# A change to a kernel

A Trainium2 kernel in raw Bass for eight cores. Each change is traced through the code before it is run; then its result is given, and at the end why.

## The inputs

From the reference program:

~~~python
kernel_name = 'mk_decoder_postln_d2_seqx_r4_b2f7f0'
~~~

The reference program's inputs, by name, type and shape, before any split over the cores:

~~~text
x: float32 [2, 1024, 256]
ctx_1024: float32 [2, 77, 256]
fside_1x16xSxS2_0: float32 [1, 16, 1024, 77]
mask_Bx1xSxS2_ik1: int32 [2, 1, 1024, 77]
L0_attn_gamma_h: float32 [256]
L0_attn_wq_h: float32 [256, 512]
L0_attn_wkv_h: float32 [256, 1024]
L0_attn_wo_h: float32 [512, 256]
L0_attn_ln_g: float32 [256]
L0_attn_ln_b: float32 [256]
L0_attn_wqkv_l: float32 [256, 1536]
L0_attn_wo_l: float32 [512, 256]
L0_attn_rt_q: float32 [256]
L0_attn_rt_kv: float32 [256]
L0_xattn_Wq: float32 [256, 256]
L0_xattn_bq: float32 [256]
L0_xattn_Wk: float32 [256, 256]
L0_xattn_bk: float32 [256]
L0_xattn_Wv: float32 [256, 256]
L0_xattn_bv: float32 [256]
L0_xattn_Wo: float32 [256, 256]
L0_ffn_fast_b: float32 [16, 16]
L0_ffn_w_fc: float32 [1024, 256]
L0_ffn_w_proj: float32 [256, 1024]
L0_ffn_u: float32 [1024, 16]
L0_ffn_v: float32 [16, 256]
L0_ffn_gate: float32 []
L1_attn_qkv_w: float32 [768, 256]
L1_attn_temperature: float32 [16, 1, 1]
L1_attn_proj_w: float32 [256, 256]
L1_attn_proj_b: float32 [256]
L1_xattn_w_out: float32 [256, 256]
L1_ffn_v_first: float32 [4, 512, 256]
L1_ffn_capital_shares: float32 [3]
L1_ffn_ln1_w: float32 [256]
L1_ffn_ln1_b: float32 [256]
L1_ffn_ln2_w: float32 [256]
L1_ffn_ln2_b: float32 [256]
L1_ffn_Wr: float32 [256, 256]
L1_ffn_Wv: float32 [256, 256]
L1_ffn_Wo: float32 [256, 256]
L1_ffn_Ws: float32 [256, 256]
L1_ffn_K_rwkv: float32 [2, 256, 1024]
L1_ffn_V_rwkv: float32 [2, 1024, 256]
L1_ffn_conf_rwkv: float32 [2, 256]
L1_ffn_W1: float32 [256, 256]
L1_ffn_W2: float32 [256, 256]
L1_ffn_W3: float32 [256, 256]
L1_ffn_conf_trans: float32 [256]
L1_ffn_w_diff: float32 [256]
L1_ffn_W_aff: float32 [256, 3]
L1_ffn_W_bridge: float32 [256, 256]
~~~

## The kernel

This version passes the check below. Parts that the changes do not touch are left out, as marked.

~~~python
from contextlib import ExitStack
import concourse.bass as bass
from concourse import mybir
F32 = mybir.dt.float32
FR = mybir.dt.float32r
BF16 = mybir.dt.bfloat16
I32 = mybir.dt.int32
ALU = mybir.AluOpType
ACT = mybir.ActivationFunctionType
AXX = mybir.AxisListType.X
P = 128
B, N, D = 2, 1024, 256
T = N // P
U = T // 2
DC = D // P
NC = 512
NH = N // NC
CORES = 8
CPB = CORES // B
NO = N // CPB
TO = NO // P
PAD = 64
NP = N + 2 * PAD
H0, DH = 8, 64
PAIRS = H0 * DH // P
NSEL = 256
KEYS = 256
H, DK = 16, 16
WIN = 64
S2 = 77
HG = 4
HID = 1024
HT = HID // P
RANK = 16
LRK = 96
WP = PAIRS * (T + 2)
WD = WP // 2
# ... lines 38 to 49 stand in the diff
NEG = -1.0e30
EPS = 1.0e-5
FIRST_CONSTS = 4
MASK_CONSTS = 6
CONSTS = 19
ONCE = 10
A_NORM = 4 * U + 1
B_NORM = 4 * U + 3
B_RESID = 4 * U + 5
C_NORM = 4 * U + 6
D_NORM = 4 * U + 8
class Ring:
    def __init__(self, name, banks, full, free):
        self.name, self.banks, self.full, self.free = name, banks, full, free
    def bank(self, k):
        return self.banks[k % len(self.banks)]
def decoder(nc, a, out):
    ctx = ExitStack()
    with ctx:
        def sb(name, cols, dt=F32, parts=P):
            return ctx.enter_context(nc.sbuf_tensor(name, [parts] + list(cols), dt))
        def sem(name):
            return ctx.enter_context(nc.semaphore(name))
        X = sb("X", [T, D])
        with ExitStack() as space:
            OHT = space.enter_context(nc.sbuf_tensor("OHT", [P, NSEL // P, N], FR))
        XN = sb("XN", [T, D])
        XT = sb("XT", [2, DC, NP], FR)
        XO = sb("XO", [TO, D])
        XOT = sb("XOT", [DC, NO])
        quarter = sb("quarter", [U])
        xw = sb("xw", [4, DC, D])
        xw0 = sb("xw0", [2, DC, D], FR)
        sc2 = sb("sc2", [D])
        kblk0 = sb("kblk0", [DC, 8, S2])
        vpad0 = sb("vpad0", [H, 32])
        ctxT = sb("ctxT", [DC, S2])
        ctxV = sb("ctxV", [D], parts=S2)
        ident = sb("ident", [P])
        identb = sb("identb", [P], BF16)
        ones = sb("ones", [P])
# ... lines 91 to 140 left out
        W2P = overlay("W2P", 22016, [HT, D])
        W1P = overlay("W1P", 24064, [DC, HID])
        uW = overlay("uW", 18944, [HT, LRK])
# ... lines 144 to 146 left out
        SQ = overlay("SQ", 0, [NH, 2, HT, NC])
        krwL = overlay("krwL", 11888, [2, DC, HID])
        vrwH = overlay("vrwH", 20480, [2, HT, D])
        vrwL = overlay("vrwL", 24576, [2, HT, D])
        heH = overlay("heH", 0, [2, HT, NO])
        heL = overlay("heL", 4096, [2, HT, NO])
# ... lines 153 to 192 left out
        W2T, W1T = r(22016, HT, D), r(24064, DC, HID)
        sum1, sum2, sc1 = r(12288, HID), r(33280, D), r(12288, HID)
        above1, above2 = r(0, HID), r(26624, HT // 2, D)
        lr_v, lr_fb, lr_u = r(17408, D, parts=RANK), r(17664, RANK, parts=RANK), r(17920, HID, parts=RANK)
        lr_us, lr_z = r(21120, HT, RANK), r(21248, DC, RANK)
        sc1c, inv1c = r(21280, HT), r(21288, HT)
# ... lines 199 to 204 left out
        Y = r(29696, 2, D)
        KT = r(0, HG, N)
        QT = r(4096, HG, NO)
        KQ = XN[:].rearrange("p t d -> p (t d)").rearrange("p (s h c) -> p s h c", s=4, h=H)
        V32 = r(16384, T, H, 32)
        Pb = r(20480, PB_SLOTS, 2, 2, NO)
        OTp = r(26624, HG, NO)
        OS = r(28672, NO)
        RC = r(29184, NO)
        junkf = r(30720, 2, D)
        wqkv1 = r(31232, DC, 3 * D)
        projp = r(32768, 4, D)
        kblk1 = r(10656, DC, 8, S2)
        vpad1 = r(30208, H, 32, parts=S2)
        w_out = r(5120, DC, D)
        biasb = r(8192, TO, H, S2)
        SC = r(2256, TO, H, S2)
        PTx = r(20480, 2, H, P, parts=S2)
        oT1 = r(28672, DC, NO)
        RT = r(29184, TO, DC, P)
        RX = r(30720, TO, H, DK)
        XP = r(29696, TO, D)
        w7 = r(16384, 7, DC, D)
        Krw = r(11888, 2, DC, HID)
        Vrw = r(24576, 2, HT, D)
        SG = r(8192, DC, NO)
        G = r(9216, DC, NO)
        ST = r(10240, DC, NO)
        TT = r(11264, DC, NO)
        SS2 = r(33792, DC, NO)
        hx = r(30720, 4, NC)
        sqx = r(32768, 2, NC)
        krwH = XT[:].rearrange("p i c n -> p (i c n)")[:, 0:2 * DC * HID].rearrange("p (x c n) -> p x c n", x=2, c=DC)
        PS = ctx.enter_context(nc.psum_tensor("PS", [P, 8, 512], F32))
        bk = [PS[:, i, :] for i in range(8)]
        def ring(name, banks):
            return Ring(name, banks, sem(f"{name}_full"), sem(f"{name}_free"))
        A = ring("act_bank", [bk[i] for i in (0, 1, 2, 3)])
        V = ring("dve_bank", [bk[i] for i in (4, 5, 6, 7)])
        SR = ring("score_bank", [PS[:, i:i + 2, :] for i in (4, 6)])
        TR = ring("probT_bank", [bk[i] for i in (1, 2)])
# ... lines 246 to 252 stand in the diff
        PJ = ring("proj_bank", [PS[:, 4:6, 0:D]])
        ld_xT = sem("ld_xT")
        ld_wqkv = [sem(f"ld_wpart{j}") for j in range(3)]
        xhi_ready = sem("xhi_ready")
        ld_ctx = sem("ld_ctx")
        ld_wheavy = sem("ld_wheavy")
        ld_mask = sem("ld_mask")
        ld_w1 = sem("ld_w1")
        ld_wqkv1 = sem("ld_wqkv1")
        ld_wout = sem("ld_wout")
        ld_w7 = sem("ld_w7")
        ld_krw, ld_vrw = sem("ld_krw"), sem("ld_vrw")
        krw_high, krw_split = sem("krw_high"), sem("krw_split")
        vrw_high, vrw_split = sem("vrw_high"), sem("vrw_split")
        xos_high, xos_split = sem("xos_high"), sem("xos_split")
        st_out = sem("st_out")
        xt_ready = sem("xt_ready")
        xth_ready = sem("xth_ready")
        ot_low = sem("ot_low")
        kq_zero = sem("kq_zero")
        wo_high = sem("wo_high")
        wo_split = sem("wo_split")
        hoh_ready = sem("hoh_ready")
        qh_ready = sem("qh_ready")
        kb_ready = sem("kb_ready")
        kb_split = sem("kb_split")
        abs_sum = sem("abs_sum")
        wqkv_high = sem("wqkv_high")
        wqkv_split = sem("wqkv_split")
        xw0_split = sem("xw0_split")
        pt_used = sem("pt_used")
        ld_low = sem("ld_low")
        ternary_ready = sem("ternary_ready")
        w_step = sem("w_step")
        lr_zero = sem("lr_zero")
        lr_ready = sem("lr_ready")
        us_ready = sem("us_ready")
        z_high = sem("z_high")
        wkv1_split = sem("wkv1_split")
        sqh_ready = sem("sqh_ready")
        ve_ready = sem("ve_ready")
# ... lines 294 to 336 left out
        ss_ready = sem("ss_ready")
        block = ctx.enter_context(nc.Block())
        class Eng:
            def __init__(self, e):
                self.e, self.n, self.k = e, {}, 0
            def step(self):
                self.k += 1
                return 1
            def steps(self):
                return self.k
            def job(self, q):
                return self.n.get(q.name, 0)
            def bank(self, q):
                return q.bank(self.job(q) - 1)
            def take(self, q):
                self.n[q.name] = self.job(q) + 1
                return self.job(q)
            def claim(self, q):
                self.n[q.name] = self.job(q) + 1
                return self.job(q) > len(q.banks)
            def space(self, q):
                return self.job(q) - len(q.banks)
            def total(self, q, k=None):
                return self.job(q) if k is None else k
        def turn_ring(k):
            return MX if 2 <= k < 6 else V
        def heads(buf, i):
            return buf[:, D * i:D * i + D].rearrange("p (h d) -> p h d", h=H)
        @block.tensor
        def _(pe):
            mm = pe.matmul
            pe.wait_ge(const_ready, FIRST_CONSTS)
            g = Eng(pe)
            xn = [0]
            def accumulate(dst, pairs, first=True, last=True):
                for i, (lhsT, rhs) in enumerate(pairs):
                    ins = mm(dst, lhsT, rhs, start=(first and i == 0), stop=(last and i == len(pairs) - 1))
                return ins
            def split3(wide, moving):
                return [(wide(0), moving(0)), (wide(0), moving(1)), (wide(1), moving(0))]
# ... lines 377 to 385 stand in the diff
                xn[0] += 1
                pe.wait_ge(xn_ready, xn[0])
                for c in range(DC):
                    for j in range(2):
                        ins = pe.transpose(s[:, 256 * c + P * j:256 * c + P * j + P],
                                           src[:, 2 * u + j, P * c:P * c + P], ident[:])
                ins.then_inc(q.full, 1)
            def turn(u, src, q=V, spins=0):
                s = claim_turn(q)
                spin(spins, s)
                turn_into(s, u, src, q)
            def await_turned():
                pe.wait_ge(V.free, g.total(V, marks["turn"][-1]))
            def turn_own(src):
                if g.claim(A):
                    pe.wait_ge(A.free, g.space(A))
                s = g.bank(A)
                for c in range(DC):
                    for j in range(TO):
                        ins = pe.transpose(s[:, NO * c + P * j:NO * c + P * j + P], src[:, j, P * c:P * c + P], ident[:])
                ins.then_inc(A.full, 1)
            def turn_tiles(src, ready, spins=0):
                for j in range(TO):
                    if g.claim(A):
                        pe.wait_ge(A.free, g.space(A))
                    s = g.bank(A)
                    if j == 0:
                        spin(spins, s)
                    pe.wait_ge(xn_ready, ready + j)
                    for c in range(DC):
                        ins = pe.transpose(s[:, P * c:P * c + P], src[:, j, P * c:P * c + P], ident[:])
                    ins.then_inc(A.full, 1)
                    mark("tile", A)
            def xo(c, t):
                return XOT[:, c, P * t:P * t + P]
            def xt(i, c, t):
                return XT[:, i, c, PAD + P * t:PAD + P * t + P]
            def xh(i, c, n):
                return XT[:, i, c, PAD + NC * n:PAD + NC * n + NC]
            def project(w, rhs):
# ... lines 426 to 442 left out
            turn(0, XN, A)
            turn(1, XN, A)
# ... lines 445 to 447 left out
            turn(2, XN, A)
            columns_of(0)
            turn(3, XN, A)
# ... lines 451 to 471 left out
            banks = []
            for k in range(4):
# ... lines 474 to 476 left out
                banks.append(s)
            pe.wait_ge(xs_split, 1)
            for t in range(T):
                pe.wait_ge(oh_ready, (t + 1))
                for k in range(2):
                    for c in range(DC):
                        for i in range(2):
                            ins = mm(banks[2 * k + c][:, 0:NSEL], XS[:, i, t, P * c:P * c + P], OH[:, t % 4, k],
# ... lines 485 to 549 left out
            def probs(k):
# ... lines 551 to 554 left out
                if k == WP - 4:
                    spin(9, s)
# ... lines 557 to 587 left out
            for k in range(-LEAD, WD):
                if k == WD - 1:
                    project_context()
                if k + LEAD == 2:
                    spin(7, bk[3])
# ... lines 593 to 602 left out
            if g.claim(A):
                pe.wait_ge(A.free, g.space(A))
            s = g.bank(A)
            for h in range(2):
                ins = accumulate(s[:, D * h:D * h + D], [(hqT[:, p, P * h:P * h + P], wo_h[:, p]) for p in range(PAIRS)])
            ins.then_inc(A.full, 1)
            mark("ho", A)
            def low_rank_columns():
                pe.wait_ge(ld_low, 48)
                if g.claim(A):
                    pe.wait_ge(A.free, g.space(A))
                s = g.bank(A)
                for m in range(HT):
                    pe.transpose(s[:, m:m + 1], sc1[0:1, P * m:P * m + P], ident[0:1, 0:1])
                    pe.transpose(s[:, RANK * (m + 1):RANK * (m + 2)], lr_u[:, P * m:P * m + P], ident[0:RANK, 0:RANK])
                for c in range(DC):
                    ins = mm(s[:, 160 + RANK * c:160 + RANK * (c + 1)], lr_v[:, P * c:P * c + P], lr_fb, start=True, stop=True)
                ins.then_inc(A.full, 1)
                mark("lr", A)
            pe.wait_ge(ot_low, T)
            pe.wait_ge(wo_split, PAIRS)
            for u in range(U):
                if u == U - 1:
                    low_rank_columns()
                    turn(0, X)
                    turned = claim_turn(V)
                if g.claim(V):
                    pe.wait_ge(V.free, g.space(V))
                s = g.bank(V)
                for j in range(2):
                    t = 2 * u + j
                    if t == T - 1:
                        turn_into(turned, 1, X, V)
                    accumulate(s[:, D * j:D * j + D],
                               [pair for p in range(PAIRS) for pair in split3(
                                   lambda i: (oTH, oTL)[i][:, p, P * t:P * t + P], lambda i: woP[:, i, p])], last=False)
                    if t == 0:
                        pe.wait_ge(A.free, g.total(A, marks["ho"][0]))
                    ins = accumulate(s[:, D * j:D * j + D],
                                     [(OHT[:, h, P * t:P * t + P], hoP[:, i, h]) for h in range(2) for i in range(2)], first=False)
                ins.then_inc(V.full, 1)
# ... lines 644 to 658 stand in the diff
                    pe.wait_ge(A.free, g.space(A))
                s = g.bank(A)
# ... lines 661 to 666 stand in the diff
            def silu_scores(i):
                n = i // (2 * DC)
                units = []
                for k in (2 * i, 2 * i + 1):
                    if g.claim(SS):
                        pe.wait_ge(SS.free, g.space(SS))
                    units.append((g.bank(SS),) + pair_heads(k))
                for p, (w, q) in enumerate(((0, qH), (0, qL), (1, qH))):
                    for s, m, heads in units:
                        for e, j in enumerate(heads):
                            rows = slice(32 * (j // 2), 32 * (j // 2) + 32)
                            ins = mm(s[:, e], kbP[rows, w, m, j], q[rows, m, NC * n:NC * n + NC], start=(p == 0), stop=(p == 2))
                        if p == 2:
                            ins.then_inc(SS.full, 1)
            def silu_out(i):
                if i % 2 == 0:
                    if g.claim(SO):
                        pe.wait_ge(SO.free, g.space(SO))
                    slot[0] = g.bank(SO)
                pe.wait_ge(masked, 2 * i + 2)
                for k in (2 * i, 2 * i + 1):
                    m, heads = pair_heads(k)
                    for e, j in enumerate(heads):
                        c = 32 * (j // 2)
                        ins = mm(slot[0][c:c + 32, :], vpad0[:, 8 * m + j], at(k)[:, e], start=(j % 2 == 0), stop=(j % 2 == 1))
# ... lines 692 to 704 stand in the diff
                if i in QUERY_BY:
                    pe.wait_ge(MX.free, g.total(MX, marks["q"][DC + QUERY_BY.index(i)]))
                if i < SILU_UNITS // 2:
                    silu_scores(i)
                if i == 0:
# ... lines 710 to 728 stand in the diff
                    pe.wait_ge(V.free, g.space(V))
                if n == 0:
                    pe.wait_ge(MX.free, g.total(MX))
                else:
                    await_turned()
                accumulate(g.bank(V)[0:LRK], project(lambda i, c: zW[:, i, c], lambda i, c: xh(i, c, n))).then_inc(V.full, 1)
                mark("z", V)
            def ffn_out(t):
                u, j = t // 2, t % 2
                if j == 0:
                    if g.claim(V):
                        pe.wait_ge(V.free, g.space(V))
                    slot[0] = g.bank(V)
                    pe.wait_ge(sq_ready, HT * (u // 2 + 1))
                q = P * (2 * (u % 2) + j)
                ins = accumulate(slot[0][:, D * j:D * j + D],
# ... lines 745 to 757 stand in the diff
                    s = g.bank(A)
                    accumulate(s, [(W1P[:, c, P * m:P * m + P], xh(i, c, n)) for c in range(DC) for i in range(2)], last=False)
                    if m == 0:
                        pe.wait_ge(V.free, g.total(V, marks["z"][n]))
                    mm(s, uS[0:LRK, P * m:P * m + P], zS[0:LRK, NC * n:NC * n + NC], start=False, stop=True).then_inc(A.full, 1)
                    mark("relu", A)
                    if n == 1 and m in OUT_AFTER:
                        ffn_out(OUT_AFTER.index(m))
            own_turned = []
            for u in range(U // 2, U):
                if u == U - 1:
                    turn(0, X)
                ffn_out(2 * u)
                ffn_out(2 * u + 1)
            turn(1, X)
            pe.wait_ge(wkv1_split, 2)
            pe.wait_ge(V.free, g.total(V, marks["turn"][-2]))
            for t in range(2):
                if g.claim(A):
                    pe.wait_ge(A.free, g.space(A))
                accumulate(g.bank(A), project(lambda i, c: xt(i, c, t), lambda i, c: wkv1P[:, i, c])).then_inc(A.full, 1)
                mark("kv", A)
            turn(2, X)
            turn(3, X)
            def split_T(i):
                if g.claim(A):
                    pe.wait_ge(A.free, g.space(A))
                s = g.bank(A)
                if i == T + TO - 2:
                    spin(6, s)
                if i == T + TO - 1:
                    pe.wait_ge(V.free, g.total(V, marks["qk"][-1]))
                else:
                    pe.wait_ge(qs_ready, i + 1)
                src = KQ[:, i % 2 if i < T else 2 + i - T].rearrange("p h c -> p (h c)")
                for hg in range(HG):
                    ins = pe.transpose(s[:, P * hg:P * hg + P], src[:, P * hg:P * hg + P], ident[:])
                ins.then_inc(A.full, 1)
                mark("split", A)
            def project_kv(t):
                pe.wait_ge(V.free, g.total(V, marks["turn"][t // 2 - U]))
# ... lines 799 to 813 left out
            for t in range(T + TO + 2):
# ... lines 815 to 822 left out
                if t >= 2:
                    split_T(t - 2)
# ... lines 825 to 866 left out
            for i in range(groups + 2):
                if 1 <= i < 3:
                    spin(4, O1.banks[0])
# ... lines 870 to 875 left out
            assert 2 * groups % len(S1.banks) == 2
# ... lines 877 to 942 left out
            def wide(q, w, src, spins=0):
# ... lines 944 to 947 left out
                if spins:
                    spin(spins, s)
# ... lines 950 to 986 left out
            for x in range(2):
                for i in range(HT // 2):
# ... lines 989 to 1004 left out
            def expert_out(x, j, dst):
                return accumulate(dst, [pair for k in range(HT) for pair in split3(
                    lambda w: (heH, heL)[w][:, x, k, P * j:P * j + P], lambda w: (vrwH, vrwL)[w][:, x, k])])
            pe.wait_ge(vrw_split, 1)
            pe.wait_ge(sq_ready, NH * HT + HT // 2)
# ... lines 1010 to 1015 left out
            pe.wait_ge(sq_ready, NH * HT + HT)
# ... lines 1017 to 1023 left out
        def _(sp):
            g = Eng(sp)
            for u in range(U):
                sp.dma_start(X[:, 2 * u:2 * u + 2], a["x"][256 * u:256 * u + 256, :].rearrange("(t p) d -> p t d", p=P)).then_inc(ld_x[u], 16)
# ... lines 1028 to 1053 left out
            sp.wait_ge(SO.full, NH * DC)
# ... lines 1055 to 1066 left out
            for w in EXPERT:
                sp.dma_start(w7[:, EXPERT.index(w)], a[w].rearrange("(c p) n -> p c n", p=P)).then_inc(ld_w7, 16)
# ... lines 1069 to 1076 left out
        def _(pool):
# ... lines 1078 to 1089 left out
            assert steps[0] == FIRST_CONSTS
# ... lines 1091 to 1109 left out
            assert steps[0] == MASK_CONSTS, steps[0]
# ... lines 1111 to 1128 left out
            assert steps[0] == CONSTS, steps[0]
# ... lines 1130 to 1206 left out
            assert norm[0] == 4 * U + 4 * TO, norm[0]
        @block.scalar
        def _(act):
# ... lines 1210 to 1215 left out
            def evac_tiles(scale=None, bias=None):
                for t in range(TO):
# ... lines 1218 to 1220 left out
                    if scale is None:
# ... lines 1222 to 1231 left out
            def evac_T(u):
                k = turned[0]
                turned[0] += 1
                job = marks["turn"][U + k]
                q = turn_ring(k)
                act.wait_ge(q.full, job)
                act.activation(XT[:, 0, :, PAD + 256 * u:PAD + 256 * u + 256],
                               q.bank(job - 1).rearrange("p (c n) -> p c n", c=DC), ACT.Copy).then_inc(xth_ready, 1)
            def square(t):
                act.activation(junkq[:, t], X[:, t], ACT.Square, accum_out=ss0[:, t:t + 1]).then_inc(ss_ready, 1)
# ... lines 1242 to 1268 left out
            for n in range(NH):
# ... lines 1270 to 1280 left out
                if n == 0:
                    act.wait_ge(rn0_ready, 1)
                    for t in range(T):
                        act.activation(XS[:, 0, t], X[:, t], ACT.Copy, scale=rn0[:, t:t + 1]).then_inc(xs_high, 1)
# ... lines 1285 to 1312 left out
                s = g.bank(SR).rearrange("p e (j k) -> p e j k", j=2)
                act.wait_ge(nm_ready, (k + 1))
                for j in range(2):
                    for e in range(2):
                        x = h + 2 * j + e
                        ins = act.activation(E[:, i % 2, x], s[:, e, j], ACT.Exp,
                                             bias=nm[:, i % 2, x:x + 1], accum_out=sm[:, i % 2, x:x + 1])
                ins.then_inc(SR.free, 1)
            def window_out(i):
                g.take(OR)
                act.wait_ge(pt_used, PAIRS * (i + 1))
                s = g.bank(OR).rearrange("p (m q) -> p m q", m=PAIRS)
                if i < T:
                    if i >= 1:
                        act.wait_ge(ot_low, i)
                    act.activation(oTs, s, ACT.Copy)
                    act.activation(oTH[:, :, P * i:P * i + P], s, ACT.Copy).then_inc(OR.free, 1)
                else:
                    act.activation(hqT[:, :, P * (i - T):P * (i - T) + P], s, ACT.Copy).then_inc(OR.free, 1)
            for k in range(-LEAD, WD + 1):
                if k + LEAD < WD:
                    window_exp(k + LEAD)
                if k >= 2 and k % 2 == 0:
                    window_out(k // 2 - 1)
            act.wait_ge(A.full, g.take(A))
            s = g.bank(A)
            act.activation(hoP[:, 0], s.rearrange("p (s d) -> p s d", s=2), ACT.Copy).then_inc(hoh_ready, 1)
            gap = kbP[:].rearrange("p w m h k -> p (w m h) k")[:, :, S2:P]
            act.activation(gap, ones[:, 0:1].unsqueeze(2).to_broadcast([P, 4 * 8, P - S2]), ACT.Copy, scale=0.0).then_inc(kb_zero, 1)
            for i in range(AT_SLOTS):
                act.activation(atR[:, i], ones[:, 0:1].unsqueeze(2).to_broadcast([P, 2, NC]), ACT.Copy, scale=0.0).then_inc(at_zero, 1)
            evac_T(0)
            evac_T(1)
            g.take(A)
            act.activation(warmed[:, 0:1], ones[:, 0:1], ACT.Silu)
            def query_high(n, m, q):
                job = marks["q"][DC * n + m]
                act.wait_ge(q.full, job)
                act.activation(qH[:, m, NC * n:NC * n + NC], q.bank(job - 1), ACT.Identity,
                               bias=cols[:, 6 + m:7 + m]).then_inc(qh_ready, 1)
# ... lines 1353 to 1376 stand in the diff
                act.activation(zS[0:LRK, NC * n:NC * n + NC], V.bank(job - 1)[0:LRK], ACT.Copy).then_inc(z_high, 1)
            z_evac(0)
            for n in range(NH):
# ... lines 1380 to 1386 stand in the diff
                    if k >= 4:
                        act.wait_ge(sq_ready, k - 3)
                    act.activation(hr[:, k % 4], g.bank(A), ACT.Relu, scale=sc1c[:, m:m + 1]).then_inc(A.free, 1)
                    act.wait_ge(A.free, g.total(A))
                    act.activation(SQ[:, n, 0, m], hr[:, k % 4], ACT.Square).then_inc(sqh_ready, 1)
            def squares(t):
                if t < 2:
                    act.wait_ge(A.full, g.take(A))
                    s = g.bank(A)
                else:
                    job = marks["kv"][t] if t < T else marks["qk"][0]
                    act.wait_ge(V.full, job)
                    s = V.bank(job - 1)
                for w in range(1 if t < T else TO):
                    k = t + w
                    if k >= 2:
                        act.wait_ge(ssq_ready, (k - 1))
                    act.activation(junkf[:, k % 2], s[:, D * w:D * w + D], ACT.Square, accum_out=ssq[:, k:k + 1]).then_inc(ssq_ready, 1)
            def split_evac(i):
                act.wait_ge(A.full, g.take(A))
                s = g.bank(A).rearrange("p (g n) -> p g n", g=HG)
                dst = KT[:, :, P * i:P * i + P] if i < T else QT[:, :, P * (i - T):P * (i - T) + P]
                act.activation(dst, s, ACT.Copy).then_inc(A.free, 1)
            act.wait_ge(A.full, g.total(A, marks["relu"][-1]))
            act.wait_ge(ld_wqkv1, 16)
            act.activation(wkv1P[:, 0], wqkv1[:, :, D:3 * D], ACT.Copy).then_inc(w_step, 1)
            zero = ones[:, 0:1].unsqueeze(2)
            pads = KQ.rearrange("p s h c -> p (s h) c")
            act.activation(pads[:, :, DK:32], zero.to_broadcast([P, 4 * H, 32 - DK]), ACT.Copy, scale=0.0).then_inc(kq_zero, 1)
            act.activation(projp, zero.to_broadcast([P, 4, D]), ACT.Copy, scale=0.0).then_inc(projp_zero, 1)
            act.wait_ge(kq_zero, 1)
            act.activation(pads[:, 0:2 * H, DK:DK + 1], zero.to_broadcast([P, 2 * H, 1]), ACT.Copy).then_inc(kq_zero, 1)
            evac_T(0)
            evac_T(1)
            squares(0)
            squares(1)
            evac_T(2)
            evac_T(3)
            for t in range(2, T + TO + 2):
                if t < T:
# ... lines 1427 to 1476 left out
            for x in range(2):
                for i in range(HT // 2):
                    act.wait_ge(A.full, g.take(A))
                    k = HT // 2 * x + i
                    if k >= 4:
                        act.wait_ge(sq_ready, NH * HT + k - 3)
# ... lines 1483 to 1486 left out
        def _(dve):
# ... lines 1488 to 1493 left out
            def stats(u, q=None, of=X, to=None, scale=None):
                x = of[:, 2 * u:2 * u + 2]
                to = of if to is None else to
                if q is not None:
                    dve.wait_ge(q.full, g.take(q))
                    s = g.bank(q).rearrange("p (t d) -> p t d", t=2)
                    if scale is None:
                        tt(to[:, 2 * u:2 * u + 2], s, x, ALU.add).then_inc(q.free, 1)
                        dve.wait_ge(q.free, g.total(q))
                    else:
                        tt(Y, s, scale[:].unsqueeze(1).to_broadcast([P, 2, D]), ALU.mult).then_inc(q.free, 1)
                        dve.wait_ge(q.free, g.total(q))
                        tt(to[:, 2 * u:2 * u + 2], Y, x, ALU.add).then_inc(dve_step, g.step())
                        dve.wait_ge(dve_step, g.steps())
                for j in range(2):
                    ins = dve.bn_stats(st[:, 2 * u + j], to[:, 2 * u + j])
                ins.then_inc(dve_step, g.step())
                dve.wait_ge(dve_step, g.steps())
                for j in range(2):
                    ins = dve.bn_aggr(mv[:, 2 * u + j], st[:, 2 * u + j])
                ins.then_inc(dve_step, g.step())
                dve.wait_ge(dve_step, g.steps())
                ins = ts(ve[:, 2 * u:2 * u + 2], mv[:, 2 * u:2 * u + 2, 1], EPS, None, ALU.add)
                ins.then_inc(ve_ready, 1)
            def normalise(u, dst, src=X):
                unit[0] += 1
                dve.wait_ge(rstd_ready, (unit[0]))
                for t in (2 * u, 2 * u + 1):
                    ins = ts(dst[:, t], src[:, t], mv[:, t, 0:1], rstd[:, t:t + 1], ALU.subtract, ALU.mult)
                ins.then_inc(xn_ready, 1)
# ... lines 1524 to 1539 left out
            def scale_turned(u):
                dve.wait_ge(A.full, g.total(A, marks["turn"][u]))
                if u >= 2:
                    dve.wait_ge(xt_ready, u - 1)
                s = A.bank(marks["turn"][u] - 1).rearrange("p (c n) -> p c n", c=DC)
# ... lines 1545 to 1552 left out
            def split_T(u):
                q = turn_ring(turned[0])
                turned[0] += 1
                g.take(q)
                dve.wait_ge(xth_ready, turned[0])
                tt(XT[:, 1, :, PAD + 256 * u:PAD + 256 * u + 256], g.bank(q).rearrange("p (c n) -> p c n", c=DC),
                   XT[:, 0, :, PAD + 256 * u:PAD + 256 * u + 256].bitcast(F32), ALU.subtract).then_inc(q.free, 1)
            def norm_all(dst, q=None, loaded=False, before=None, after=None, mid=None, scale=None, first=0):
                for u in range(first, U):
# ... lines 1562 to 1565 left out
                    if q is not None and u == U - 1:
                        split_T(0)
                        if mid:
                            mid()
                    stats(u, q, scale=scale)
                    if q is not None and u == U - 1:
                        split_T(1)
                    if u >= 1:
                        normalise(u - 1, dst)
                normalise(U - 1, dst)
                if after:
                    after()
                if q is not None:
                    split_T(2)
                    split_T(3)
            for u in range(U):
                dve.wait_ge(ld_x[u], 16)
                stats(u)
                if u >= 1:
                    normalise(u - 1, XN)
            dve.wait_ge(ld_routes, 32)
            scale_turned(0)
            normalise(U - 1, XN)
# ... lines 1589 to 1619 left out
            for t in range(T):
                ins = stt(XS[:, 1, t], X[:, t], rn0[:, t:t + 1], XS[:, 0, t].bitcast(F32), ALU.mult, ALU.subtract)
# ... lines 1622 to 1704 left out
            for h in range(2):
                if h:
                    dve.wait_ge(ternary_ready, 2 + h)
                rows = slice(HT // 2 * h, HT // 2 * h + HT // 2)
                ternary(W2P[:, rows], W2T[:, rows], sc2[:].unsqueeze(1).to_broadcast([P, HT // 2, D]), above2)
            high = uW[:, :, 0:64].rearrange("p m (b k) -> p m b k", b=2)[:, :, :, 0:RANK]
            zv = [zW[:, i].rearrange("p c (b k) -> p c b k", b=3)[:, :, :, 0:RANK] for i in range(2)]
            def low_rank_factors():
# ... lines 1713 to 1715 left out
                done(dve.tensor_copy(sc1c, s[:, 0:HT]))
                done(dve.reciprocal(inv1c, sc1c))
                tt(lr_us, s[:, RANK:RANK * (HT + 1)].rearrange("p (m k) -> p m k", m=HT),
                   inv1c.unsqueeze(2).to_broadcast([P, HT, RANK]), ALU.mult)
                ts(lr_z, s[:, 160:160 + DC * RANK].rearrange("p (c k) -> p c k", c=DC), cols[:, 12:13], None, ALU.mult).then_inc(A.free, 1)
                dve.wait_ge(A.free, g.total(A, job))
            def low_rank_parts():
                dve.wait_ge(lr_zero, 2)
                z = lr_z.unsqueeze(2).to_broadcast([P, DC, 3, RANK])
                dve.tensor_copy(zv[0], z)
                done(dve.tensor_copy(high, lr_us.unsqueeze(2).to_broadcast([P, HT, 2, RANK])))
                tt(uW[:, :, 64:64 + RANK], lr_us, uW[:, :, 0:RANK].bitcast(F32), ALU.subtract).then_inc(us_ready, 1)
                tt(zv[1], z, zv[0].bitcast(F32), ALU.subtract).then_inc(lr_ready, 1)
            def z_low(n):
                dve.wait_ge(V.full, g.take(V))
                dve.wait_ge(z_high, n + 1)
                cut = slice(NC * n, NC * n + NC)
                tt(zS[32:32 + RANK, cut], g.bank(V)[32:32 + RANK], zS[32:32 + RANK, cut].bitcast(F32), ALU.subtract).then_inc(V.free, 1)
            def low_query(n, m):
                q = MX if n else V
                g.take(q)
                dve.wait_ge(qh_ready, DC * n + m + 1)
                cut = slice(NC * n, NC * n + NC)
                stt(qL[:, m, cut], g.bank(q), cols[:, 6 + m:7 + m], qH[:, m, cut].bitcast(F32), ALU.add, ALU.subtract).then_inc(q.free, 1)
            stats(0, V)
            stats(1, V)
            normalise(0, X)
            stats(2, V)
            normalise(1, X)
            split_T(0)
            low_rank_factors()
            split_T(1)
            low_rank_parts()
            stats(3, V)
            normalise(2, X)
            low_query(0, 0)
            low_query(0, 1)
            normalise(3, X)
            dve.wait_ge(ld_mask, 16)
            ts(maskN, maskI, 0.0, None, ALU.not_equal).then_inc(mask_ready, 1)
            dve.wait_ge(mask_ready, 1)
            for k in range(SILU_UNITS):
# ... lines 1758 to 1786 stand in the diff
                dve.wait_ge(dve_step, g.steps())
                dve.wait_ge(sqh_ready, k + 1)
                tt(SQ[:, n, 1, m], sqf[:, k % 2], SQ[:, n, 0, m].bitcast(F32), ALU.subtract).then_inc(sq_ready, 1)
                if k == HT + OUT_AFTER[1]:
                    stats(0, V, scale=sc2)
            stats(1, V, scale=sc2)
            normalise(0, X)
            def low_weights():
                dve.wait_ge(w_step, 3)
                tt(wkv1P[:, 1], wqkv1[:, :, D:3 * D], wkv1P[:, 0].bitcast(F32), ALU.subtract).then_inc(wkv1_split, 2)
            norm_all(X, V, mid=low_weights, scale=sc2, first=2)
            def own_tokens(u):
                own_rows, rows = XO[:].rearrange("p t d -> p (t d)"), X[:, 2 * u:2 * u + 2].rearrange("p t d -> p (t d)")
                if u == 0:
                    ins = ts(own_rows, rows, quarter[:, 0:1], None, ALU.mult)
                else:
                    ins = stt(own_rows, rows, quarter[:, u:u + 1], own_rows, ALU.mult, ALU.add)
                if u < U - 1:
                    done(ins)
                else:
                    ins.then_inc(own_ready, 1)
            dve.wait_ge(v_zero, 2)
            dve.wait_ge(kq_zero, 2)
            for t in range(T + 1):
                if 1 <= t <= U:
                    own_tokens(t - 1)
                if t == U + 1:
                    for j in range(TO):
                        dve.tensor_copy(KQ[:, 2 + j, :, DK:DK + 1], negc[:].unsqueeze(2))
                dve.wait_ge(rqk_ready, (t + 1))
                q = A if t < 2 else V
                if t < 2:
                    dve.wait_ge(A.full, marks["kv"][t])
                    s = A.bank(marks["kv"][t] - 1)
                else:
                    dve.wait_ge(V.full, g.take(V))
                    s = g.bank(V)
                if t < T:
                    if t >= 2:
                        dve.wait_ge(A.full, g.total(A, marks["split"][t - 2]))
# ... lines 1827 to 1939 left out
            for x in range(2):
                for i in range(HT // 2):
                    dve.wait_ge(A.free, g.total(A, marks["expert_relu"][HT // 2 * x + i]))
                    k = HT // 2 * x + i
                    done(tt(sqx[:, k % 2], hx[:, k % 4], hx[:, k % 4], ALU.mult))
                    dve.wait_ge(sqh_ready, NH * HT + k + 1)
# ... lines 1946 to 1990 left out
    for core in range(CORES):
# ... lines 1992 to 2007 left out
~~~

## The check

Each version is built for the chip and then run in the instruction-level simulator with its race detector on. The run must end, and the outputs must be finite and agree with the reference within bounds. A version can fail by a data race, a semaphore race, a deadlock, NaN or inf, wrong values, a read of memory that it has not written, or a refusal by the build. The simulator fills memory that was never written with NaN and refuses most reads of bytes that still belong to an earlier tile.

## Change 1, to the kernel above

~~~diff
--- before.py
+++ after.py
@@ -38,12 +38,12 @@
 LEAD = 3
 QUERY_AT = (2, 4)
 QUERY_BY = (4, 6)
-HEADS_AT = (6, 7)
+HEADS_AT = (7, 8)
 SILU_PAIRS = ((0, 2), (4, 6), (1, 3), (5, 7))
 SILU_UNITS = NH * DC * 4
 AT_SLOTS = 6
-TURN_AT = (3, 4)
-Z_AT = 6
+HEADS_IN = (1, 2)
+TURN_AT = (4, 5)
 OUT_AFTER = (3, 4, 6, 7)
 PB_SLOTS = 6
 EXPERT = ("Wr", "Wv", "Wo", "Ws", "W1", "W2", "W3")
@@ -246,7 +246,7 @@
         OR = ring("wout_bank", [bk[i] for i in (0, 3)])
         SS = ring("silu_bank", [PS[:, 2 * i:2 * i + 2, :] for i in range(3)])
         SO = ring("values_bank", [bk[6]])
-        MX = ring("mixed_bank", [bk[7]])
+        MX = ring("mixed_bank", [bk[i] for i in (7, 6, 7, 7, 7, 7, 7, 7)])
         S1 = ring("self_bank", [PS[:, 2 * i:2 * i + 2, :] for i in range(3)])
         O1 = ring("sout_bank", [bk[6]])
         R1 = ring("den_bank", [bk[7]])
@@ -377,9 +377,14 @@
             def spin(n, s):
                 for _ in range(n):
                     mm(s, zeros[:, 0:P], zeros[:], start=True, stop=True)
+            def claim(q):
+                if q is MX:
+                    if g.take(MX) > 2:
+                        pe.wait_ge(MX.free, g.job(MX) - 1)
+                elif g.claim(q):
+                    pe.wait_ge(q.free, g.space(q))
             def claim_turn(q):
-                if g.claim(q):
-                    pe.wait_ge(q.free, g.space(q))
+                claim(q)
                 mark("turn", q)
                 return g.bank(q)
             def turn_into(s, u, src, q):
@@ -644,15 +649,13 @@
             mark("l0", V)
             pe.wait_ge(xw0_split, 1)
             def query(n, m, q):
-                if g.claim(q):
-                    pe.wait_ge(q.free, g.space(q))
+                claim(q)
                 s = g.bank(q)
                 if m == 0:
                     pe.wait_ge(q.free, g.total(q, marks["turn"][-1]))
                 accumulate(s, project(lambda i, c: xw0[:, i, c, P * m:P * m + P], lambda i, c: xh(i, c, n))).then_inc(q.full, 1)
                 mark("q", q)
-            for m in range(DC):
-                query(0, m, V)
+            query(0, 0, V)
             pe.wait_ge(us_ready, 1)
             for i in range(2):
                 if g.claim(A):
@@ -661,6 +664,7 @@
                 for j in range(4):
                     ins = pe.transpose(s[0:LRK, P * j:P * j + P], uW[:, 4 * i + j].bitcast(F32), ident[:])
                 ins.then_inc(A.full, 1)
+            query(0, 1, V)
             pe.wait_ge(kb_split, 1)
             pe.wait_ge(kb_zero, 1)
             slot = [None]
@@ -692,13 +696,13 @@
                 if i % 2 == 1:
                     ins.then_inc(SO.full, 1)
             def heads_product(u, q):
-                if g.claim(q):
-                    pe.wait_ge(q.free, g.space(q))
+                claim(q)
                 s = g.bank(q)
                 for j in range(2):
                     t = 2 * u + j
                     ins = accumulate(s[:, D * j:D * j + D], [(oTx[:, c, P * t:P * t + P], xw[:, 3, c]) for c in range(DC)])
                 ins.then_inc(q.full, 1)
+            spin(2, V.bank(g.job(V)))
             pe.wait_ge(V.free, g.total(V, marks["q"][0]))
             pe.wait_ge(A.free, g.total(A))
             for i in range(SILU_UNITS // 2 + 2):
@@ -710,19 +714,23 @@
                     pe.wait_ge(V.free, g.total(V))
                 if i < 2:
                     turn(2 + i, X, MX)
+                if i == 2:
+                    spin(3, MX.banks[0])
+                    pe.wait_ge(MX.free, i)
+                if i in HEADS_AT:
+                    pe.wait_ge(SO.free, DC)
+                    heads_product(HEADS_AT.index(i), MX)
+                if i == SILU_UNITS // 2 + 1:
+                    spin(6, SS.banks[0][:, 0])
+                    turn(1, X, MX)
                 if i >= 2:
                     silu_out(i - 2)
                 if i in QUERY_AT:
                     query(1, QUERY_AT.index(i), MX)
-                if i in HEADS_AT:
-                    pe.wait_ge(SO.free, DC)
-                    heads_product(HEADS_AT.index(i), MX)
-                if i >= SILU_UNITS // 2:
-                    turn(i - SILU_UNITS // 2, X, MX)
+                if i == SILU_UNITS // 2:
+                    spin(6, SS.banks[0][:, 0])
+                    turn(0, X, MX)
             pe.wait_ge(SS.free, g.total(SS))
-            pe.wait_ge(SO.free, g.total(SO))
-            assert V.bank(g.job(V)) is not MX.banks[0], g.job(V)
-            heads_product(2, V)
             pe.wait_ge(ternary_ready, 4)
             def low_rank_product(n):
                 if g.claim(V):
@@ -745,13 +753,15 @@
                                  [(SQ[:, u // 2, i, k, q:q + P], W2P[:, k]) for k in range(HT) for i in range(2)])
                 if j == 1:
                     ins.then_inc(V.full, 1)
+            pe.wait_ge(SO.free, g.total(SO))
             low_rank_product(0)
-            heads_product(3, V)
             for n in range(NH):
                 for m in range(HT):
+                    if n == 0 and m in HEADS_IN:
+                        heads_product(2 + HEADS_IN.index(m), V)
                     if n == 0 and m in TURN_AT:
                         turn(2 + TURN_AT.index(m), X)
-                    if n == 0 and m == Z_AT:
+                    if (n, m) == (1, 0):
                         low_rank_product(1)
                     if g.claim(A):
                         pe.wait_ge(A.free, g.space(A))
@@ -1353,24 +1363,24 @@
             def heads_copy(i):
                 act.wait_ge(SO.full, g.take(SO))
                 act.activation(oTx[:, i % DC, NC * (i // DC):NC * (i // DC) + NC], g.bank(SO), ACT.Copy).then_inc(SO.free, 1)
-            for m in range(DC):
-                query_high(0, m, V)
+            query_high(0, 0, V)
             for i in range(2):
                 act.wait_ge(A.full, g.take(A))
                 act.activation(uS[0:LRK, 4 * P * i:4 * P * i + 4 * P], g.bank(A)[0:LRK], ACT.Copy).then_inc(A.free, 1)
+            query_high(0, 1, V)
             act.wait_ge(at_zero, AT_SLOTS)
             for k in range(SILU_UNITS):
                 act.wait_ge(SS.full, g.take(SS))
                 act.activation(at(k)[0:S2], g.bank(SS)[0:S2], ACT.Silu, scale=DK ** -0.5).then_inc(SS.free, 1)
-                if k in (1, 3):
-                    evac_T(2 + k // 2)
+                if k in (1, 2):
+                    evac_T(1 + k)
                 if k in (5, 9):
                     query_high(1, k // 9, MX)
                 if k in (7, 11, 15):
                     heads_copy(k // 4 - 1)
             evac_T(0)
+            evac_T(1)
             heads_copy(NH * DC - 1)
-            evac_T(1)
             def z_evac(n):
                 job = marks["z"][n]
                 act.wait_ge(V.full, job)
@@ -1380,7 +1390,7 @@
                 for m in range(HT):
                     if n == 0 and m in TURN_AT:
                         evac_T(2 + TURN_AT.index(m))
-                    if n == 0 and m == Z_AT:
+                    if (n, m) == (1, 0):
                         z_evac(1)
                     act.wait_ge(A.full, g.take(A))
                     k = HT * n + m
@@ -1758,29 +1768,28 @@
                 n = k // (4 * DC)
                 dve.wait_ge(SS.free, k + 1)
                 tt(at(k)[0:S2], at(k)[0:S2], maskN[:, NC * n:NC * n + NC].unsqueeze(1).to_broadcast([S2, 2, NC]), ALU.mult).then_inc(masked, 1)
-                if k in (1, 3):
-                    split_T(2 + k // 2)
+                if k in (1, 2):
+                    split_T(1 + k)
                 if k in (5, 9):
                     low_query(1, k // 9)
-                if k == 11:
+                if k == 13:
                     stats(0, MX)
-                if k == 13:
+                if k == 14:
                     stats(1, MX)
                     normalise(0, X)
-                if k == 14:
                     normalise(1, X)
             split_T(0)
             split_T(1)
-            stats(2, V)
             z_low(0)
-            stats(3, V)
-            normalise(2, X)
-            normalise(3, X)
             for k in range(NH * HT):
                 n, m = k // HT, k % HT
-                if k in TURN_AT:
-                    split_T(2 + TURN_AT.index(k))
-                if k == Z_AT:
+                if k in HEADS_IN:
+                    stats(1 + k, V)
+                if k in (3, 4):
+                    normalise(k - 1, X)
+                if k in (5, 6):
+                    split_T(k - 3)
+                if k == HT:
                     z_low(1)
                 dve.wait_ge(A.free, g.total(A, marks["relu"][k]))
                 tt(sqf[:, k % 2], hr[:, k % 4], hr[:, k % 4], ALU.mult).then_inc(dve_step, g.step())
~~~

### Trace

1. Hunks in order.
   - Constants: HEADS_AT (7,8), new HEADS_IN (1,2), TURN_AT (4,5), Z_AT gone.
   - MX ring: eight entries over banks 7,6,7,7,7,7,7,7.
   - PE: new `claim` with an MX rule (job above 2 waits MX.free >= job-1), used by claim_turn, query and heads_product.
   - PE: query(0,1) moves behind the uW transposes; a new spin(2) goes on the next V bank.
   - Silu loop: spin(3, MX.banks[0]) and an MX.free wait at i=2; heads products before silu_out; spin(6, SS.banks[0][:, 0]) with turns 0 and 1 at i=8 and 9.
   - FFN loop: heads products 2 and 3 move inside it, z product 1 moves to (1,0), and the SO.free wait moves.
   - ACT and DVE: matching reorders.

2. MX job count. PE takes turn 2, turn 3, query(1,0), query(1,1), heads 0, heads 1, turn 0, turn 1. That is eight jobs on banks 7,6,7,7,7,7,7,7, so the list is never wrapped. DVE takes split_T twice, low_query twice, stats(0), stats(1), split_T twice, in the same order. turn_ring gives MX for k=2..5, which is turns 2, 3, 0, 1. The counts agree.

3. Is bank 6 free for job 2? Job 2 makes no wait, but at i=0 `pe.wait_ge(V.free, g.total(V))` precedes the first turn, so V banks 6 and 7 are drained. SO also lives in bank 6. Its first use is silu_out(0) at i=2, after `pe.wait_ge(MX.free, i)` with i=2, so both turns have been split by then. Closed by that wait.

4. Now the line before that wait: `spin(3, MX.banks[0])`. `spin` issues `mm(s, zeros[:, 0:P], zeros[:], start=True, stop=True)`, a real write of s. MX.banks[0] is bank 7, which holds turn 2 (job 1, issued at i=0). Its readers are ACT evac_T(2) and DVE split_T(2), and the DVE read increments MX.free to 1. What has PE waited on when the spin is issued?
   - i=1: job 2 makes no MX wait. Its xn_ready wait concerns normalise(3), which DVE issues before the silu loop.
   - i=2, silu_scores(2): jobs 5 and 6 on a ring of three, so SS.free >= 2 and >= 3.
   - i=2 is not in QUERY_BY, so there is no MX wait there.
   
   SS.free=3 is given by ACT after silus 0, 1 and 2. ACT does evac_T(2) after silu 1, so with its strict FIFO the ACT read precedes.

5. Does SS.free=3 also cover the DVE read? DVE at k=1 waits SS.free >= 2, multiplies by the mask, then in split_T waits xth_ready and reads bank 7. ACT's silu 2 waits only SS.full; `at(k)` for k=2 is a fresh slot of six, and no wait on `masked` is printed there. Nothing from DVE after k=1 reaches ACT or PE by then; silu_out's `masked` wait comes later in the iteration. So PE's zero write of bank 7 and DVE's read of it are unordered. If the spin comes first, the low part becomes 0 minus the high part. If they overlap, it is a TensorE write against a VectorE read in one bank, which the Trainium skill's PSUM page calls a collision. `pe.wait_ge(MX.free, i)` would order them, but it stands after the spin.

6. The spins at i=8 and 9 write `SS.banks[0][:, 0]`, PSUM bank 0. Unit k sits in ring slot k%3, so unit 15 (job 16, issued at i=7) is in slot 0, and its e=0 half is bank 0. At i=8 PE has waited MX.free >= 5 for heads 1, and `masked` >= 14 in silu_out(6). The mask multiply of unit 13 needs SS.free >= 14. Unit 15's silu gives SS.free=16, and nothing before the spin asks for that. At i=9, turn 0's waits (MX.free >= 6, then normalise(0) on DVE at k=14) reach SS.free >= 15 only. The wait for `g.total(SS)` follows the loop. So zeros may overwrite unit 15's scores while ACT reads them: a second unordered pair.

7. spin(2, V.bank(g.job(V))): the next V bank held the job three before query(0,1). query(0,0) waits V.free up to the last turn's job. If the V jobs run turn, turn, output, q, q, the overwritten bank is that turn's, already freed. The lines around the l0 mark are partly left out, so this is not counted as a fault.

8. Deadlock in the silu loop?
   - i=7: heads 0 needs SO.free >= 2, from heads_copy at ACT k=7 and 11. These need silu_out(1) and (3), at i=3 and 5, already issued.
   - MX job 5 needs MX.free >= 4, from low_query at k=9.
   - DVE k=13 stats(0) needs heads 0, issued at i=7 before silu_out(5).
   - Heads 1 needs MX.free >= 5; silu_out(6) needs masked 14, which DVE gives before stats(0).
   - Turn 0 needs normalise(0), at k=14. ACT runs evac_T(0), evac_T(1), then heads_copy(3); PE issues turn 1 before silu_out(7), which feeds it.
   
   No cycle.

9. FFN loop. V order on PE: z0, heads 2, heads 3, turn 2, turn 3, z1. On DVE: z_low(0), stats at k=1 and 2, split_T at k=5 and 6, z_low at k=8. They match. Heads 2 reads oTx after `pe.wait_ge(SO.free, g.total(SO))`. The V banks shared with SS, SO and MX are covered by the SS.free total, the SO.free total and the MX.free total in low_rank_product at n=0. Turn 2 at m=4 needs normalise(2) at DVE k=3, which needs relu 2 only. ACT's evac at m=4 follows. This part is orderly.

10. Query order: ACT does query_high(0,0), the uS copies, query_high(0,1), in PE's order. DVE's low_query(0,1) waits qh_ready 2. Closed.

11. Weighing: two placements of spin write PSUM banks that still have a pending reader. The first met is i=2 on bank 7 against DVE's split_T(2); the second is bank 0 against ACT's silu of unit 15. Neither pair has an ordering chain in the printed waits, whatever the timing. Wrong values could follow, but the unordered access itself should be flagged first. The forecast is a data race.

Verdict before the run: it fails with a data race (chance of passing: 6 in 100).

### Result

The version failed with a data race.

~~~text
PsumBankConflict: PSUM bank conflict (core 0): PE WRITE(PS) and the earlier DVE READ(PS) both use PSUM bank 7, partitions 0-31, and nothing orders them: the earlier instruction is DVE instruction #273 and engine PE is only synchronized with DVE instructions through #269.
Prior Instruction I-4250 : DVE TensorTensor wait:S[xth_ready]>=3 out=[dt.float32r@XT_set+2880:[[4608, 128], [1152, 2], [1, 256]]] in=[dt.float32@PS_set+3584:[[4096, 128], [1, 512]], dt.float32@XT_set+576:[[4608, 128], [1152, 2], [1, 256]]] op=AluOpType.subtract  update:S[mixed_bank_free]++1
Current Instruction I-1329 :  PE Matmult out=[dt.float32@PS_set+3584:[[4096, 128], [1, 512]]] in=[dt.bfloat16@zeros_set:[[512, 128], [1, 512]], dt.bfloat16@zeros_set:[[512, 128], [1, 128]]] start_tensor_calc=True stop_tensor_calc=True tile_size=(128, 128) tile_position=(0, 0) 
~~~

## Trying a fix

Steps 4 and 5 found it: the PE write is `spin(3, MX.banks[0])`, the DVE read #273 is the subtract of `split_T(2)`, and PE knows DVE only through #269. Step 6's twin, `SS.banks[0][:, 0]`, is mended too: slot 1 has no unit after 13.

~~~diff
--- before.py
+++ after.py
@@ -716,11 +716,11 @@
                     turn(2 + i, X, MX)
                 if i == 2:
+                    pe.wait_ge(MX.free, i)
                     spin(3, MX.banks[0])
-                    pe.wait_ge(MX.free, i)
                 if i in HEADS_AT:
                     pe.wait_ge(SO.free, DC)
                     heads_product(HEADS_AT.index(i), MX)
                 if i == SILU_UNITS // 2 + 1:
-                    spin(6, SS.banks[0][:, 0])
+                    spin(6, SS.banks[1][:, 0])
                     turn(1, X, MX)
                 if i >= 2:
@@ -729,5 +729,5 @@
                     query(1, QUERY_AT.index(i), MX)
                 if i == SILU_UNITS // 2:
-                    spin(6, SS.banks[0][:, 0])
+                    spin(6, SS.banks[1][:, 0])
                     turn(0, X, MX)
             pe.wait_ge(SS.free, g.total(SS))
~~~

MX.free at 2 means both `split_T` reads are over, and each followed its ACT read through `xth_ready`. For the late spins, `silu_out(6)` has waited for masked 14, which DVE gives only after SS.free 14, so unit 13 has left bank 2. No count changes and no wait is added. What remains is a hidden fault in the FFN reorder, where `oTx` is read after the first squares may be written; its placement is left out. Chance of passing: 83 in 100.

The patched version passed the check.

The run confirms the `MX.free` hunk; the patched version was not run on a chip. It cures the fault by moving the existing wait ahead of the spin. The spin gives up its overlap with the bank 6 read, though a wait for 1 would do for bank 7. "Step 6's twin" is no fault: `silu_out(6)` waits SO.free >= 3, given by `heads_copy(2)` after silu 15. The two bank hunks were not needed, nor tested alone. "What remains is a hidden fault in the FFN reorder" was a guess about left-out lines: the placement of `oTx` is not printed, and the run reported no such fault.

## Why change 1 failed

The deciding rule comes from the code and the message: a PSUM bank and quadrant may be rewritten only once its last reader on another engine is ordered before the write, here by a wait. Before the change no spin stood there, and the one-bank MX ring made each claim wait for the previous job's release.

A chip could be harmed (not run). By the Trainium skill's PSUM page, a TensorE write overlapping a VectorE read in one bank and quadrant is a collision with wrong data.

The trace in hindsight. Steps 4 and 5 decided it: the bank and the reader are those of the message, and the wait that was missing before the spin is the one that the patched version puts there.

Step 6 is false at "nothing before the spin asks for that". `silu_out(6)` takes SO job 4 on a one-bank ring, so it waits SO.free >= 3. The third increment is `heads_copy(2)`, which ACT issues at k=15, after silu 15. Bank 0's read therefore precedes the spin at i=8. "reach SS.free >= 15 only" for i=9 falls with it.

Step 11's "two placements of spin write PSUM banks that still have a pending reader" should be one, and its "Neither pair has an ordering chain in the printed waits" holds only for the pair on bank 7. The patched version moves both later spins to bank 2, which is safe too, but their old bank was already protected by that SO.free wait.

Step 7 is false at "The lines around the l0 mark are partly left out": the loop over `u` and the diff's hunks print all of them. They give the V jobs as turn, turn, output, q, q, so the bank under `spin(2, V.bank(g.job(V)))` is the last turn's, for which `query(0, 0, V)` has already waited; the step's conclusion stands without its condition.

To carry over. When a filler matmul is added between jobs of a PSUM ring, check that a wait which orders the bank's last reader before the filler stands ahead of the filler itself. Count waits inside claims of other rings too, since through an in-order engine they may order the reader.
